# Last expert's final row tile: gather the output rows early, add on chip, and store plainly instead of scatter-adding

A Trainium2 kernel in raw Bass, reviewed for correctness before it was run.

## The reference

~~~python
import numpy as np
import jax
import jax.numpy as jnp
def _softmax(x, axis=-1):
    return jax.nn.softmax(x, axis=axis)
def _gelu(x):
    return jax.nn.gelu(x, approximate=True)
def _silu(x):
    return jax.nn.silu(x)
def _sigmoid(x):
    return jax.nn.sigmoid(x)
def _layernorm(x, axis=-1, eps=1e-05):
    m = jnp.mean(x, axis=axis, keepdims=True)
    v = jnp.var(x, axis=axis, keepdims=True)
    return (x - m) / jnp.sqrt(v + eps)
def _scatter_add(tgt, idx, src, axis=0):
    return tgt.at[idx].add(src)
def _segment_sum(src, seg, n):
    return jax.ops.segment_sum(src, seg, n)
kernel_name = 'mk_adaln_ffn_d1_seqx_r2_54912a'
def setup_inputs(seed: int=0):
    np.random.seed(seed)
    _w = jnp.asarray
    def _rec_inputs():
        import jax
        import jax.numpy as jnp
        _rk = jax.random.key(seed)
        x = -7.109e-05 + 0.9999 * jax.random.normal(jax.random.fold_in(_rk, 1), (8, 512, 512), jnp.float32)
        _lenS = 512 - jax.random.randint(jax.random.fold_in(_rk, 7), (8,), 0, max(1, 512 // 4) + 1, jnp.int32)
        _lenS2 = 512 - jax.random.randint(jax.random.fold_in(_rk, 8), (8,), 0, max(1, 512 // 4) + 1, jnp.int32)
        cond_512 = 0.0061147 + 1.02565 * jax.random.normal(jax.random.fold_in(_rk, 11), (8, 256), jnp.float32)
        return (x, cond_512)
    x, cond_512 = _rec_inputs()
    def _L0_cond_setup():
        import jax, jax.numpy as jnp
        import numpy as np
        W_DIM = 256
        CLAMP = 256.0
        key = jax.random.key(seed)
        ks = jax.random.split(key, 6)
        B, L, C = (8, 4096, 512)
        return {'x': jax.random.normal(ks[0], (B, L, C), dtype=jnp.float32), 'w': jax.random.normal(ks[1], (B, W_DIM), dtype=jnp.float32), 'weight': jax.random.normal(ks[2], (C, C), dtype=jnp.float32), 'bias': jax.random.normal(ks[3], (C,), dtype=jnp.float32), 'affine_w': jax.random.normal(ks[4], (C, W_DIM), dtype=jnp.float32), 'affine_b': jnp.ones((C,), dtype=jnp.float32)}
    _L0_cond_all = _L0_cond_setup()
    _L0_cond_in = {k: v for k, v in _L0_cond_all.items() if k in ('weight', 'bias', 'affine_w', 'affine_b')}
    del _L0_cond_all
    def _L0_ffn_setup():
        import jax, jax.numpy as jnp
        import numpy as np
        from math import ceil
        CAPACITY_FACTOR = 2.0
        MIN_CAPACITY = 4
        key = jax.random.key(seed)
        ks = jax.random.split(key, 4)
        B, S, D, Di, E = (4, 1024, 512, 2048, 8)
        x = jax.random.normal(ks[0], (B, S, D), dtype=jnp.float32)
        Wr = jax.random.normal(ks[1], (D, E), dtype=jnp.float32) * D ** (-0.5)
        W1 = jax.random.normal(ks[2], (E, D, Di), dtype=jnp.float32) * D ** (-0.5)
        b1 = jnp.zeros((E, Di), dtype=jnp.float32)
        W2 = jax.random.normal(ks[3], (E, Di, D), dtype=jnp.float32) * Di ** (-0.5)
        b2 = jnp.zeros((E, D), dtype=jnp.float32)
        return {'x': x, 'Wr': Wr, 'W1': W1, 'b1': b1, 'W2': W2, 'b2': b2}
    _L0_ffn_all = _L0_ffn_setup()
    _L0_ffn_in = {k: v for k, v in _L0_ffn_all.items() if k in ('Wr', 'W1', 'b1', 'W2', 'b2')}
    del _L0_ffn_all
    return {'x': x, 'cond_512': cond_512, 'L0_cond_weight': _L0_cond_in['weight'], 'L0_cond_bias': _L0_cond_in['bias'], 'L0_cond_affine_w': _L0_cond_in['affine_w'], 'L0_cond_affine_b': _L0_cond_in['affine_b'], 'L0_ffn_Wr': _L0_ffn_in['Wr'], 'L0_ffn_W1': _L0_ffn_in['W1'], 'L0_ffn_b1': _L0_ffn_in['b1'], 'L0_ffn_W2': _L0_ffn_in['W2'], 'L0_ffn_b2': _L0_ffn_in['b2']}
def reference(x, cond_512, L0_cond_weight, L0_cond_bias, L0_cond_affine_w, L0_cond_affine_b, L0_ffn_Wr, L0_ffn_W1, L0_ffn_b1, L0_ffn_W2, L0_ffn_b2):
    import jax
    import jax.numpy as jnp
    def _L0_cond_ref(x, w, weight, bias, affine_w, affine_b):
        import jax, jax.numpy as jnp
        import numpy as np
        W_DIM = 256
        CLAMP = 256.0
        B, L, C = x.shape
        gain = 1.0 / np.sqrt(W_DIM).astype(np.float32)
        styles = w @ (affine_w * gain).T + affine_b
        ws = weight[None, :, :] * styles[:, None, :]
        dcoefs = jax.lax.rsqrt(jnp.sum(ws * ws, axis=2) + 1e-08)
        xm = x * styles[:, None, :]
        y = jnp.einsum('blc,oc->blo', xm, weight)
        y = y * dcoefs[:, None, :]
        y = jnp.clip(y + bias, -CLAMP, CLAMP)
        return y
    def _L0_ffn_ref(x, Wr, W1, b1, W2, b2):
        import jax, jax.numpy as jnp
        import numpy as np
        from math import ceil
        CAPACITY_FACTOR = 2.0
        MIN_CAPACITY = 4
        B, S, D = x.shape
        E = Wr.shape[1]
        N = B * S
        k = max(MIN_CAPACITY, ceil(N * CAPACITY_FACTOR / E))
        xt = x.reshape(N, D)
        scores = jax.nn.softmax(xt @ Wr, axis=-1)
        G, idx = jax.lax.top_k(scores.T, k)
        X_in = xt[idx]
        h = jax.nn.gelu(jnp.einsum('ekd,edh->ekh', X_in, W1) + b1[:, None, :], approximate=False)
        X_e = jnp.einsum('ekh,ehd->ekd', h, W2) + b2[:, None, :]
        contrib = (G[..., None] * X_e).reshape(E * k, D)
        out = jnp.zeros((N, D), dtype=x.dtype).at[idx.reshape(-1)].add(contrib)
        return out.reshape(B, S, D)
    x = x + _L0_ffn_ref(_L0_cond_ref(x, cond_512, L0_cond_weight, L0_cond_bias, L0_cond_affine_w, L0_cond_affine_b), L0_ffn_Wr, L0_ffn_W1, L0_ffn_b1, L0_ffn_W2, L0_ffn_b2)
    return x
_drawn_inputs = setup_inputs
def setup_inputs(seed=0):
    import zlib
    import numpy as np
    out = dict(_drawn_inputs(seed))
    spreads = {'L0_cond_affine_b': (1.0, 0.2), 'L0_ffn_b1': (0.0, 0.272), 'L0_ffn_b2': (0.0, 0.1)}
    factors = {}
    for name, (base, spread) in spreads.items():
        noise = np.random.default_rng([zlib.crc32(name.encode()), seed]).standard_normal(out[name].shape)
        drawn = base * np.exp(spread * noise) if base else spread * noise
        out[name] = jnp.asarray(drawn.astype(out[name].dtype))
    for name, factor in factors.items():
        out[name] = (out[name] * factor).astype(out[name].dtype)
    return out
~~~

## The kernel before

This version passed the check below.

Parts that the change does not touch are left out, as marked.

~~~python
import concourse.bass as bass
from concourse import mybir
from contextlib import ExitStack
def adaln_moe_kernel(nc, x0T, xT, x, condT, WT, biasT, affWT, WrT, W1, b1T, W2, b2, out):
    f32 = mybir.dt.float32
    f32r = mybir.dt.float32r
    bf16 = mybir.dt.bfloat16
    i32 = mybir.dt.int32
    u32 = mybir.dt.uint32
    u16 = mybir.dt.uint16
    ALU = mybir.AluOpType
    ACT = mybir.ActivationFunctionType
    AX = mybir.AxisListType
    NB = 8
    NT = 32
    E = 8
    K = 1024
    NJ = 16
    NBLK = 2 * NJ
    NX = E - 1
    CLAMP = 256.0
    y_d = nc.dram_tensor("y_rows", (NT * 128, 1024), u16, kind="Internal").ap()
    tab_d = [nc.dram_tensor(f"slots{e}", (K, 2), i32, kind="Internal").ap() for e in range(2, E)]
    ctx = ExitStack()
    with ctx:
        def sb(name, shape, dt):
            return ctx.enter_context(nc.sbuf_tensor(name, shape, dt))
        def sem(name):
            return ctx.enter_context(nc.semaphore(name))
        KB = 1024
# ... lines 31 to 34 left out
        XT = at("XT", 0, [128, 7, 2, 2, 512], f32r)
        RG = at("RG", 56, [128, 2, 3584], f32r)
        RAW = at("RAW", 84, [128, 3, 4, 256], f32)
        ST = at("ST", 96, [128, 4, 256], f32)
        PU = at("PU", 100, [128, 4, 512], f32)
        H = at("H", 108, [128, 16, 1024], f32)
        XR = at("XR", 108, [128, 4, 1024], u16)
        XU = at("XU", 116, [128, 4, 8, 128], u16)
        XF = at("XF", 124, [128, 2, 512], f32)
# ... lines 44 to 46 left out
        WK = at("WK", 0, [128, 14, 2, 512], f32r)
        HK = at("HK", 108, [128, 16, 2, 512], f32r)
# ... lines 49 to 54 left out
        HS = at("HS", 148, [128, 3, 2, 512], f32r)
        HF = at("HF", 160, [128, 2, 512], f32)
        OB = at("OB", 164, [128, 4, 512], f32)
        BG0 = at("BG0", 132, [128, 4, 512], f32)
        XC = at("XC", 0, [128, 2, 2, 4, 512], f32r)
        YH = at("YH", 32, [128, 4, 512], f32r)
        YL = at("YL", 40, [128, 4, 512], f32r)
        WSQ = at("WSQ", 48, [128, 4, 512], f32)
        WHL = at("WHL", 56, [128, 2, 4, 512], f32r)
        YT = [at("YT0", 128, [128, 4, 512], f32), at("YT1", 136, [128, 4, 512], f32)]
        WTraw = at("WTraw", 144, [128, 4, 512], f32)[:, :, :]
        AWT = at("AWT", 152, [128, 2, 512], f32)[:, :, :]
        XB = [at(f"XB{i}", 156 + 8 * i, [128, 4, 512], f32)[:, :, :] for i in range(2)]
        B2 = sb("B2", [128, 2, 512], f32)
        RH = sb("RH", [128, 5, NT, 8], bf16)
        HM = sb("HM", [128, NT, 8], bf16)
        S = sb("S", [128, NT, E], f32)
        S2 = sb("S2", [128, 256], f32)
        slot = sb("slot", [128, NT, E], u32)
        VS = sb("VS", [128, NT, E, 2], i32)
        IG = sb("IG", [128, E - 2, 8, 2], u32)
        ident = sb("ident", [128, 128], f32)
        io128 = sb("io128", [128, 128], f32)
        BO = sb("BO", [128, 128], bf16)
        TRI = sb("TRI", [128, 128], bf16)
        b1 = sb("b1", [128, E * NJ], f32)
        idx = sb("idx", [128, 2, 8], u32)
        G = sb("G", [128, 2, 8], f32)
# ... lines 83 to 88 left out
        IR = sb("IR", [128, 128], f32r)
        RW = sb("RW", [128, 4, 2 * E], f32r)
        L1 = sb("L1", [2 * E, 512], f32)
        PS = sb("PS", [2 * E, E], f32)
        BOS = sb("BOS", [128, 128], bf16)
        KCB = sb("KCB", [128, 3], bf16)
# ... lines 95 to 106 left out
        SC = OB[:, :, :].rearrange("p c n -> p (c n)")
# ... lines 108 to 113 left out
        XW = XF[:, :, :].rearrange("p a n -> p (a n)")
# ... lines 115 to 136 left out
        TT = early([11, 8], i32)
        C0 = early([8], i32)
        CN = early([8, 8], i32)
# ... lines 140 to 146 left out
        ON = early([128], bf16)
        OS = early([128], bf16)
        DT = early([128], bf16)
# ... lines 150 to 155 left out
        OHT = OH0[:, :, :, :].rearrange("p q k n -> p q (k n)").rearrange("p q (n k) -> p q n k", k=8)
        V = sb("V", [128, 5, 2, NT], bf16)
# ... lines 158 to 160 left out
        PC, PB, PD, PA = 0, 1, 2, 3
        BBt = ctx.enter_context(nc.psum_tensor("BBt", [128, 4, 512], f32))
        Pt = ctx.enter_context(nc.psum_tensor("Pt", [128, 4, 512], f32))
        BB = [BBt[:, i, :] for i in range(4)]
        TB, IB = Pt[:, 0, :], Pt[:, 1, :]
        AB = [Pt[:, 2, :], Pt[:, 3, :]]
        def token(e, c):
            return idx[:, e, c:c + 1] if e < 2 else IG[:, e - 2, c, 0:1]
        def gate(e, c):
            return G[:, e, c:c + 1] if e < 2 else IG[:, e - 2, c, 1:2].bitcast(f32)
        YP = [WSQ[:, :, :].rearrange("p c n -> p (c n)").bitcast(u16).rearrange("p (t k n) -> p t k n", t=4, k=8),
# ... lines 172 to 178 left out
        def halves(n):
            return XF[:, n % 2, :].bitcast(u16).rearrange("p (n h) -> p n h", h=2)
        def x_block(t):
            return 6 + 2 * t
        def asf(ap):
            return ap.bitcast(f32)
        PROD = {1: (1, 1), 2: (2, 2), 3: (6, 0), 4: (0, 6), 5: (3, 4), 6: (4, 5), 7: (5, 3)}
        def wslot(g):
            return RG[:, g % 2, :].rearrange("p (l w n) -> p l w n", l=2, w=7)
        def w2slot(j):
            return RG[:, j % 2, 0:1024].rearrange("p (l n) -> p l n", l=2)
        def hslot(j):
            return RG[:, j % 2, 1024:3072].rearrange("p (l n) -> p l n", l=2)
        XFB = XF[:, :, :].rearrange("p a (b n) -> p (a b) n", b=2)
        P1C, U3 = PU[:, 0, :], PU[:, 1, :]
        def U2(g):
            return PU[:, 2 + g % 2, :]
        def hcol(t):
            return 512 + 128 * t if t < 4 else 128 * (t - 4)
        def wk(jj):
            j = jj % 16
            if jj < 16 * (NX - 1) or j >= 14:
                return w2slot(j)
            return WK[:, (2, 10, 6, 8, 12, 4, 0)[j // 2] + j % 2, :, :]
        def hk(j):
            return HK[:, j, 0, 0:256].rearrange("p (l n) -> p l n", l=2)
        def bg(n, t):
            return BGx[:, t, :] if n < NX - 1 else H[:, t, 512:1024]
        def ob(n, t):
            return OBx[:, t, :] if n < NX - 1 else H[:, 8 + t, 512:1024]
        def raw_released(eng, u):
            n, k = u // 16, u % 16
            if k < 8:
                eng.wait_ge(s_wlr, 8 * n + k + 1)
            else:
                eng.wait_ge(s_v2l, 16 * n + 2 * (k - 8) + 2)
        s_c = {n: sem(f"s_c_{n}") for n in ("aff", "cond", "small", "bias", "b1")}
        s_one = sem("s_one")
        s_wt = [sem(f"s_wt{c}") for c in range(4)]
        s_x0 = [sem(f"s_x0{c}") for c in range(4)]
        s_x = [sem(f"s_x{i}") for i in range(2)]
        s_id = sem("s_id")
        s_cst = sem("s_cst")
        s_sp = sem("s_sp")
        s_sty = sem("s_sty")
        s_wsq = sem("s_wsq")
        s_dp = sem("s_dp")
        s_dvv = sem("s_dvv")
        s_dsq = sem("s_dsq")
        s_dco = sem("s_dco")
        s_wth = sem("s_wth")
        s_wtl = sem("s_wtl")
        s_xmh = sem("s_xmh")
        s_xml = sem("s_xml")
        s_cp = sem("s_cp")
        s_ce = sem("s_ce")
        s_cl = sem("s_cl")
        s_yh = sem("s_yh")
        s_yl = sem("s_yl")
        s_wr = sem("s_wr")
        s_idr = sem("s_idr")
# ... lines 240 to 244 left out
        s_rt = [sem(f"s_rt{i}") for i in range(4)]
        s_rp = sem("s_rp")
        s_l1 = sem("s_l1")
        s_lt = sem("s_lt")
        s_xt = [sem(f"s_xt{i}") for i in range(4)]
        s_it = sem("s_it")
        s_il = sem("s_il")
        s_hm = sem("s_hm")
        s_yd = [sem(f"s_yd{i}") for i in range(4)]
        s_o0 = sem("s_o0")
        s_s2t = sem("s_s2t")
        s_cnt = sem("s_cnt")
        s_cnt0 = sem("s_cnt0")
        s_pc0 = sem("s_pc0")
        s_m0 = sem("s_m0")
        s_rk0 = sem("s_rk0")
        s_pc = sem("s_pc")
        s_rr = sem("s_rr")
        s_off = sem("s_off")
        s_slot = sem("s_slot")
        s_slt = sem("s_slt")
        s_V = sem("s_V")
        s_v = sem("s_v")
        s_p = sem("s_p")
        s_R = sem("s_R")
        s_oh = sem("s_oh")
        s_im = sem("s_im")
        s_imc = sem("s_imc")
        s_idx = sem("s_idx")
        s_vs = sem("s_vs")
        s_sl = sem("s_sl")
        s_tab = sem("s_tab")
        s_ig = sem("s_ig")
        s_raw1 = [sem(f"s_raw1{j}") for j in range(3)]
        s_raw2 = [sem(f"s_raw2{j}") for j in range(3)]
        s_raw = [sem(f"s_raw{j}") for j in range(3)]
        s_w1h = sem("s_w1h")
        s_w1l = sem("s_w1l")
        s_w2h = sem("s_w2h")
        s_w2l = sem("s_w2l")
        s_A = sem("s_A")
        s_B = sem("s_B")
        s_Bt = sem("s_Bt")
        s_g = sem("s_g")
        s_hl = sem("s_hl")
        s_ev = sem("s_ev")
        s_bg = sem("s_bg")
        s_ob = sem("s_ob")
        s_sc = sem("s_sc")
        s_sS = sem("s_sS")
        s_whr = sem("s_whr")
        s_whs = sem("s_whs")
        s_wlr = sem("s_wlr")
        s_wls = sem("s_wls")
        s_P = {i: sem(f"s_P{i}") for i in range(1, 8)}
        s_cp1 = sem("s_cp1")
        s_u2 = sem("s_u2")
        s_u3 = sem("s_u3")
        s_cc = sem("s_cc")
        s_c12 = sem("s_c12")
        s_gdb = sem("s_gdb")
# ... lines 306 to 308 left out
        s_hh = sem("s_hh")
        s_hlo = sem("s_hlo")
        s_Bc = sem("s_Bc")
        s_th = sem("s_th")
# ... lines 313 to 325 left out
        def _(eng):
# ... lines 327 to 388 left out
            def transposes(r):
# ... lines 390 to 393 left out
                if r >= 8 and (r - 8) % 8 == 0 and r > 8:
                    eng.wait_ge(s_hlo, 2 * (r - 8) - 16 + 4)
                eng.dma_start_transpose(XU[:, r % 4, :, :], XR[:, r % 4, :]).then_inc(s_xt[r % 4], 16)
            for r in range(4):
# ... lines 398 to 412 left out
            for u in range(3):
                load_raw(u)
            for n in range(NX):
                for k in range(16):
                    u = 16 * n + k
                    if u >= 3:
                        load_raw(u)
                    if k == 4 and n + 1 < NX:
                        eng.wait_ge(s_bg, 4 + 8 * n)
                        load_b2(n + 2)
                    if n + 1 < NX and k >= 13:
                        for q in ((0, 1, 2, 3), (4, 5), (6, 7))[k - 13]:
                            transposes(16 + 8 * n + q)
            for i in range(4):
                eng.wait_ge(s_yd[i], 16 * 8)
            eng.wait_ge(s_sc, 16 * (8 + 8 * NX))
        @block.gpsimd
        def _(eng):
# ... lines 431 to 479 left out
            def gather(r, e, c):
                if r >= 4:
                    eng.wait_ge(s_xt[r % 4], 16 * (r // 4))
                eng.indirect_dma_start(
                    XR[:, r % 4, :], None, y_d[:, :],
                    bass.IndirectOffsetOnAxis(token(e, c), 0)).then_inc(s_gat[r % 4], 16)
            def slot_rows(e):
                for t in range(NT):
                    eng.indirect_dma_start(
                        tab_d[e - 2][:, :], bass.IndirectOffsetOnAxis(slot[:, t, e:e + 1], 0),
                        VS[:, t, e, :], None, bounds_check=K - 1, oob_is_err=False).then_inc(s_tab, 16)
                eng.wait_ge(s_tab, 16 * NT * (e - 1))
                eng.dma_start(IG[:, e - 2, :, :],
                              tab_d[e - 2].rearrange("(c p) w -> p c w", c=8).bitcast(u32)).then_inc(s_ig, 16)
            def gather_pairs(n):
# ... lines 495 to 498 left out
                if n:
                    eng.wait_ge(s_hlo, 16 * n - 14)
                for m in range(4):
                    gather(8 + 8 * n + 2 * m, n + 1, 4 + m)
                    gather(9 + 8 * n + 2 * m, n + 1, m)
            def scatter(k, e, c, src):
                eng.wait_ge(s_ob, k + 1)
                eng.indirect_dma_start(
                    out[:, :], bass.IndirectOffsetOnAxis(token(e, c), 0),
                    src, None,
                    compute_op=ALU.add).then_inc(s_sc, 16)
            for i in range(4):
                eng.wait_ge(s_yd[i], 16 * 8)
            eng.wait_ge(s_idx, 1)
            for c in range(8):
                gather(c, 0, c)
            eng.tensor_copy(VS[:, :, :, 1].bitcast(f32), S[:, :, :]).then_inc(s_vs, 1)
            for i in range(4):
                eng.wait_ge(s_xt[i], 32)
            for q in range(4):
                eng.wait_ge(s_A, 8 + 2 * q)
                eng.dma_start(out[1024 * q:1024 * q + 1024, :], x[1024 * q:1024 * q + 1024, :]).then_inc(s_o0, 16)
            eng.wait_ge(s_o0, 64)
            for t in range(4):
                scatter(t, 0, t, OB[:, t, :])
            gather_pairs(0)
            eng.wait_ge(s_sc, 64)
            for t in range(4):
                scatter(4 + t, 0, 4 + t, OB[:, t, :])
            eng.wait_ge(s_vs, 1)
            eng.wait_ge(s_sl, 1)
            for n in range(NX):
                if n + 1 < NX:
                    slot_rows(n + 2)
                    gather_pairs(n + 1)
                eng.wait_ge(s_sc, 16 * (8 + 8 * n))
                for t in range(8):
                    scatter(8 + 8 * n + t, n + 1, t, ob(n, t))
        @block.scalar
        def _(eng):
            def xm_hi(b, cs):
                eng.wait_ge(s_x[b % 2], 16 * ((b + 1) // 2))
                if b >= 2:
                    eng.wait_ge(s_cp, 4 * (b - 1))
                for c in cs:
                    eng.activation(XC[:, b % 2, 0, c, :], XB[b % 2][:, c, :], ACT.Copy,
                                   scale=sty[:, c, b:b + 1]).then_inc(s_xmh, 1)
            def evac(b, o):
                eng.wait_ge(s_cp, 4 * b + o + 1)
                if b >= 2:
                    eng.wait_ge(s_yl, 4 * (b - 1))
                eng.activation(YT[b % 2][:, o, :], BB[o][:, :], ACT.Identity,
                               scale=dco[:, o, b:b + 1], bias=biasc[:, o:o + 1]).then_inc(s_ce, 1)
            def y_hi(b, c):
                if b and c == 0:
                    eng.wait_ge(s_rp, b)
                eng.wait_ge(s_cl, 4 * b + c + 1)
                eng.activation(YH[:, c, :], YT[b % 2][:, c, :], ACT.Copy).then_inc(s_yh, 1)
            def upper(b, c):
                if b >= 2 and c == 0:
                    for t in range(4):
                        eng.wait_ge(s_rt[t], 16 * (b - 1))
                eng.wait_ge(s_cl, 4 * b + c + 1)
                eng.activation(planes(b, 0, c), words(b, c)[:, :, :, 1], ACT.Copy).then_inc(s_pu, 1)
            def l1(b):
                eng.wait_ge(s_rp, b + 1)
                if b:
                    eng.wait_ge(s_lt, b)
# ... lines 567 to 628 left out
            def x_upper(r):
# ... lines 630 to 635 left out
                if r >= 16 and (r - 8) % 8 == 0:
                    eng.wait_ge(s_hlo, 2 * (r - 8) - 16 + 6)
                eng.activation(halves(r)[:, :, 1], XU[:, r % 4, 0:4, :].rearrange("p c n -> p (c n)"),
                               ACT.Copy).then_inc(s_it, 1)
# ... lines 640 to 687 left out
            def gelu_db(g):
                j = 2 * g + 1
                eng.wait_ge(s_cc, g + 1)
                if g % 8 == 3:
                    eng.wait_ge(s_sc, 16 * (8 + 8 * (g // 8)))
                eng.activation(H[:, j % 16, :].rearrange("p (a n) -> p a n", a=2), (Pt, BBt)[g % 2][:, PB:PD + 1, :],
                               ACT.Gelu, bias=hidden_bias(j)).then_inc(s_gdb, 1)
# ... lines 695 to 715 left out
            def tail_hi(j):
                eng.wait_ge(s_hlo, 16 * (NX - 1) + j + 1)
                eng.activation(hk(j)[:, 0, :], H[:, j, 384:512], ACT.Copy).then_inc(s_th, 1)
            def gated_bias(n, t):
                e = n + 1
                if t == 0:
# ... lines 722 to 724 left out
                    else:
                        eng.wait_ge(s_ig, 16 * (e - 1))
                eng.activation(bg(n, t), B2[:, e % 2, :], ACT.Copy, scale=gate(e, t)).then_inc(s_bg, 1)
            eng.wait_ge(s_cst, 5)
            eng.activation(gtab[:, :], gtab[:, :], ACT.Gelu)
# ... lines 730 to 760 left out
            for t in range(4):
                eng.activation(BG0[:, t, :], B2[:, 0, :], ACT.Copy, scale=G[:, 0, 4 + t:5 + t]).then_inc(s_bg, 1)
            for n in range(NX):
                for k in range(8):
                    g = 8 * n + k
# ... lines 766 to 777 left out
                for j in range(1, 16):
                    chunk_hi(16 * n + j)
                    if n + 1 < NX and j in (6, 8, 10, 12):
                        x_upper(16 + 8 * n + j - 6)
                        x_upper(17 + 8 * n + j - 6)
                    if n + 1 < NX and j in (7, 9, 11, 13):
                        xp_hi(4 * n + 4 + (j - 7) // 2)
                    if n == NX - 1:
                        tail_hi(j - 1)
                        if j >= 8:
                            gated_bias(n, j - 8)
                    elif j >= 14:
                        eng.wait_ge(s_hlo, 16 * n + 2 * j - 16)
                        for t in range(4):
                            gated_bias(n, 4 * (j - 14) + t)
                if n + 1 < NX:
                    hi_raw(8 * n + 8)
                    hi_S(8 * n + 8)
# ... lines 796 to 798 left out
        def _(eng):
# ... lines 800 to 806 left out
            def style(c):
                eng.wait_ge(s_sp, c + 1)
                eng.scalar_tensor_tensor(sty[:, c, :], (TB, IB, *AB)[c][:, 0:8], 1.0 / 16.0,
                                         affb[:, c:c + 1].broadcast_to([128, NB]), ALU.mult, ALU.add).then_inc(s_sty, 1)
            def xm_lo_chunk(b, c):
                eng.wait_ge(s_xmh, 4 * b + c + 1)
                eng.scalar_tensor_tensor(XC[:, b % 2, 1, c, :], XB[b % 2][:, c, :], sty[:, c, b:b + 1],
                                         asf(XC[:, b % 2, 0, c, :]), ALU.mult, ALU.subtract).then_inc(s_xml, 1)
            style(0)
            style(1)
            for c in range(4):
# ... lines 818 to 822 left out
                if c == 1:
                    style(3)
                    eng.wait_ge(s_sty, 4)
                    eng.tensor_tensor(sty2[:, :, :], sty[:, :, :], sty[:, :, :], ALU.mult).then_inc(s_sty, 1)
            def xm_lo(b, cs):
                eng.wait_ge(s_x[b % 2], 16 * ((b + 1) // 2))
# ... lines 829 to 833 left out
            link(eng.tensor_scalar(BO[:, :], Jm[:, :], 0.0, None, ALU.is_equal))
            link(eng.scalar_tensor_tensor(TRI[:, :], Jt[:, :], 128.0, BO[:, :], ALU.is_gt, ALU.mult))
            link(eng.tensor_scalar(BOS[:, :], BO[:, :], 2.0 ** 64, None, ALU.mult))
            eng.tensor_scalar(DT[:, :], Jt[:, :], 128.0, -1.0, ALU.is_lt, ALU.mult)
# ... lines 838 to 845 left out
            eng.wait_ge(s_dp, 16)
            eng.tensor_scalar(dv[:, :, :], Pt[:, :, 64:64 + NB], 1e-8, None, ALU.add).then_inc(s_dvv, 1)
            eng.wait_ge(s_dsq, 1)
            link(eng.reciprocal(dr[:, :, :], dsq[:, :, :]))
            link(eng.tensor_tensor(de[:, :, :], dv[:, :, :], dr[:, :, :], ALU.mult))
            link(eng.tensor_tensor(de[:, :, :], de[:, :, :], dr[:, :, :], ALU.mult))
            link(eng.tensor_scalar(de[:, :, :], de[:, :, :], -0.5, 1.5, ALU.mult, ALU.add))
            eng.tensor_tensor(dco[:, :, :], dr[:, :, :], de[:, :, :], ALU.mult).then_inc(s_dco, 1)
            def clip(b, o):
                eng.wait_ge(s_ce, 4 * b + o + 1)
# ... lines 856 to 867 left out
            def softmax(q):
# ... lines 869 to 875 left out
                eng.wait_ge(s_ex, q + 1)
                link(eng.tensor_reduce(sm[:, :], ex[:, :, :], AX.X, ALU.add))
                link(eng.reciprocal(rs[:, :], sm[:, :]))
                eng.tensor_tensor(S[:, 4 * q:4 * q + 4, :], ex[:, :, :],
                                  rs[:, :, None].broadcast_to([128, 4, E]), ALU.mult).then_inc(s_S, 1)
            for b in range(NB):
                clip(b, 0)
# ... lines 883 to 907 left out
            link(eng.tensor_reduce(lg[:, :, :], Pt[:, :, 16:16 + 2 * E].rearrange("p t (h e) -> p t e h", h=2), AX.X,
                                   ALU.add))
            link(eng.tensor_reduce(mx[:, :], lg[:, :, :], AX.X, ALU.max))
            eng.tensor_tensor(lg[:, :, :], lg[:, :, :], mx[:, :, None].broadcast_to([128, 4, E]),
                              ALU.subtract).then_inc(s_lg, 1)
            eng.wait_ge(s_ex, NB)
            link(eng.tensor_reduce(sm[:, :], ex[:, :, :], AX.X, ALU.add))
            link(eng.reciprocal(rs[:, :], sm[:, :]))
            last = eng.tensor_tensor(S0[:, NT - 4:NT], ex[:, :, 0], rs[:, :], ALU.mult)
            eng.tensor_tensor(S[:, NT - 4:NT, :], ex[:, :, :],
                              rs[:, :, None].broadcast_to([128, 4, E]), ALU.mult).then_inc(s_S, 1)
            link(last)
            C0f, CNf = C0[:, :].bitcast(f32), CN[:, :, :].bitcast(f32)
            for m in range(10):
                link(eng.tensor_tensor(ge0[:, :, :], S0[:, None, :].broadcast_to([128, 7, NT]),
                                       C0f[:, 1:8, None].broadcast_to([128, 7, NT]), ALU.is_ge))
                with nc.allow_low_precision(reason="counts up to 32 are exact"):
                    eng.tensor_reduce(cnt0[:, :], ge0[:, :, :], AX.X, ALU.add).then_inc(s_cnt0, 1)
                eng.tensor_tensor(CN[:, :, :], C0[:, :, None].broadcast_to([128, 8, 8]),
                                  TT[:, m + 1:m + 2, :].broadcast_to([128, 8, 8]), ALU.bitwise_or).then_inc(s_v, 1)
# ... lines 928 to 936 left out
            tot, rk = AB[1][:, 0:2 * NT], AB[1][:, 2 * NT:4 * NT]
            link(eng.tensor_tensor_scan(sc0[:, :], tot, sw0.rearrange("p k t -> p (k t)"), 0.0, ALU.add, ALU.add))
            link(eng.tensor_tensor(sw0[:, :, :].rearrange("p k t -> p (k t)"), sc0[:, :], rk, ALU.add))
            link(eng.tensor_tensor(sw0[:, :, :], sw0[:, :, :], mge[:, :, :], ALU.mult))
            link(eng.scalar_tensor_tensor(sl0[:, :], sw0[:, 0, :], -1.0, sw0[:, 1, :], ALU.add, ALU.add))
            eng.tensor_scalar(slo0[:, :], sl0[:, :], 127, None, ALU.bitwise_and)
            link(eng.tensor_scalar(shi0[:, :], sl0[:, :], 7, None, ALU.arith_shift_right))
# ... lines 944 to 952 left out
            def count(n):
                step = 1 << (28 - 2 * n)
                fine = step < 1 << 16
                for k in range(1, 4):
                    dst = (junk, sg, se)[k - 1]
                    last = eng.tensor_scalar(dst if fine else dst[:, 0:128].bitcast(bf16), S2[:, :] if fine else S2h, candf[:, k:k + 1], None, ALU.is_ge, ALU.add,
                                             accum_out=cnt[:, k - 1:k])
                last.then_inc(s_cnt, 1)
# ... lines 961 to 971 left out
            def ranks():
                for h in range(2):
                    q = slice(128 * h, 128 * h + 128)
                    eng.tensor_scalar(mg[:, q], S2[:, q], thr, None, ALU.is_gt, ALU.add, accum_out=r1[:, h:h + 1])
                    last = eng.tensor_scalar(me[:, q], S2[:, q], thr, None, ALU.is_equal, ALU.add,
                                             accum_out=r1[:, 2 + h:3 + h])
                last.then_inc(s_rr, 1)
                eng.wait_ge(s_rr, 1)
                for h in range(2):
                    q = slice(128 * h, 128 * h + 128)
                    eng.tensor_tensor_scan(sg[:, q], mg[:, q], mg[:, q], 0.0, ALU.add, ALU.max)
                    last = eng.tensor_tensor_scan(se[:, q], me[:, q], me[:, q], 0.0, ALU.add, ALU.max)
                link(last)
            def offsets():
                eng.wait_ge(s_off, 1)
                for h in range(2):
                    q = slice(128 * h, 128 * h + 128)
                    eng.scalar_tensor_tensor(sa[:, q], sg[:, q], IB[:, h:h + 1], mg[:, q], ALU.add, ALU.mult)
                    eng.scalar_tensor_tensor(sbq[:, q], se[:, q], IB[:, 2 + h:3 + h], me[:, q],
                                             ALU.add, ALU.mult).then_inc(s_slot, 1)
            def slots():
                eng.wait_ge(s_slt, 1)
# ... lines 994 to 1012 left out
            def build_rhs(e):
# ... lines 1014 to 1023 left out
                if e:
                    eng.tensor_tensor(RH[:, :, :, :], V[:, :, 1, :, None].broadcast_to([128, 5, NT, 8]),
                                      HM[:, None, :, :].broadcast_to([128, 5, NT, 8]), ALU.mult).then_inc(s_R, 1)
                else:
                    eng.tensor_tensor(RH0, V[:, :, 0:1, :].broadcast_to([128, 5, 8, NT]),
                                      HM0[:, None, :, :].broadcast_to([128, 5, 8, NT]), ALU.mult).then_inc(s_R, 1)
            def build_oh(e, q):
                if e:
# ... lines 1032 to 1036 left out
            def finish_idx(e):
                eng.wait_ge(s_im, 4 * e + 4)
                v = IB[:, 0:40].rearrange("p (v h) -> p h v", v=5)
                with nc.allow_low_precision(reason="token numbers below 4096 are exact"):
                    eng.tensor_reduce(idx[:, e, :], v[:, :, 0:2], AX.X, ALU.add).then_inc(s_idx, 1)
                eng.tensor_reduce(G[:, e, :], v[:, :, 2:5], AX.X, ALU.add).then_inc(s_imc, 1)
            build_rhs(0)
            for q in range(4):
# ... lines 1045 to 1054 left out
            def x_lower(r):
# ... lines 1056 to 1063 left out
                if r >= 16 and (r - 8) % 8 == 0:
                    eng.wait_ge(s_hlo, 2 * (r - 8) - 16 + 6)
                eng.tensor_copy(halves(r)[:, :, 0], XU[:, r % 4, 4:8, :].rearrange("p c n -> p (c n)")).then_inc(s_il, 1)
            def x_lo(n):
# ... lines 1068 to 1090 left out
            def sums(g):
# ... lines 1092 to 1099 left out
                first = chain[0]
                eng.tensor_tensor(ST[:, 0, :], r[:, 0, :], r[:, 1, :], ALU.add).then_inc(s_v, 1)
                eng.tensor_tensor(ST[:, 2, :], r[:, 0, :], r[:, 2, :], ALU.subtract)
                eng.wait_ge(s_v, first)
# ... lines 1104 to 1117 left out
            def u2(g):
                eng.wait_ge(s_cp1, g + 1)
                eng.wait_ge(s_P[6], g + 1)
                eng.tensor_tensor(U2(g), banks(g)[:, PB, :], P1C, ALU.add).then_inc(s_u2, 1)
            def u3(g):
                eng.wait_ge(s_P[7], g + 1)
                eng.tensor_tensor(U3, banks(g)[:, PB, :], P1C, ALU.add).then_inc(s_u3, 1)
            def c22_c21(g):
                eng.wait_ge(s_P[4], g + 1)
                eng.wait_ge(s_u3, g + 1)
                eng.tensor_tensor(banks(g)[:, PB:PD + 1, :], banks(g)[:, PC:PD + 1:2, :],
                                  U3[:, None, :].broadcast_to([128, 2, 512]), ALU.add).then_inc(s_cc, 1)
            def c12(g):
                eng.wait_ge(s_P[3], g + 1)
                eng.wait_ge(s_u2, g + 1)
                eng.tensor_tensor(banks(g)[:, PC, :], banks(g)[:, PC, :], U2(g), ALU.add).then_inc(s_c12, 1)
            def chunk_lo(jj):
                n, j = jj // 16, jj % 16
                u = 16 * n + 8 + j // 2
                eng.wait_ge(s_v2h, jj + 1)
                eng.tensor_tensor(wk(jj)[:, 1, :], RAW[:, u % 3, :, :].rearrange("p b n -> p (b n)")
                                  [:, 512 * (j % 2):512 * (j % 2) + 512], asf(wk(jj)[:, 0, :]),
                                  ALU.subtract).then_inc(s_v2l, 1)
                eng.wait_ge(s_hh, jj + 1)
                eng.tensor_tensor(hslot(j)[:, 1, :], H[:, j, :], asf(hslot(j)[:, 0, :]),
                                  ALU.subtract).then_inc(s_hlo, 1)
            def tail_lo(j):
                eng.wait_ge(s_th, j + 1)
                eng.tensor_tensor(hk(j)[:, 1, :], H[:, j, 384:512], asf(hk(j)[:, 0, :]),
                                  ALU.subtract).then_inc(s_tl, 1)
            def evac(n, t):
                e = n + 1
                eng.wait_ge(s_yt, 8 * n + t + 1)
                eng.wait_ge(s_bg, 4 + 8 * n + t + 1)
                eng.scalar_tensor_tensor(ob(n, t), (Pt, BBt)[t // 4][:, t % 4, :], gate(e, t),
                                         bg(n, t), ALU.mult, ALU.add).then_inc(s_ob, 1)
            def evac_add():
                eng.wait_ge(s_b2[0], 16)
                for t in range(4):
                    if t < 3:
                        eng.wait_ge(s_Bt, t + 1)
                    else:
                        eng.wait_ge(s_B, NJ)
                    eng.tensor_tensor(OB[:, t, :], BB[t][:, :], B2[:, 0, :], ALU.add).then_inc(s_ev, 1)
            def evac_mul(t):
                eng.wait_ge(s_imc, 1)
                eng.wait_ge(s_ev, t + 1)
                eng.tensor_scalar(OB[:, t, :], OB[:, t, :], G[:, 0, t:t + 1], None, ALU.mult).then_inc(s_ob, 1)
            def evac_second(t):
                if t == 0:
                    eng.wait_ge(s_sc, 64)
                if t < 3:
                    eng.wait_ge(s_Bt, 4 + t)
                else:
                    eng.wait_ge(s_B, NBLK)
                eng.wait_ge(s_bg, t + 1)
                eng.scalar_tensor_tensor(OB[:, t, :], BB[t][:, :], G[:, 0, 4 + t:5 + t], BG0[:, t, :],
                                         ALU.mult, ALU.add).then_inc(s_ob, 1)
            w1_lo(0)
            w1_lo(1)
            prepare()
            count(0)
            select(0)
            count(1)
            x_lower(0)
            for t in range(3):
# ... lines 1184 to 1223 left out
            for n in range(NX):
# ... lines 1225 to 1227 left out
                        lo_raw(g + 1)
                    u2(g)
                    if k:
                        c12(g - 1)
                    else:
                        sums(g + 1)
                        lo_raw(g + 1)
                    u3(g)
                    if k == 7:
                        chunk_lo(16 * n)
                    if k < 7:
                        lo_S(g + 1)
                    c22_c21(g)
                    if k < 6:
                        sums(g + 2)
                c12(8 * n + 7)
                for j in range(1, 16):
                    chunk_lo(16 * n + j)
                    if n + 1 < NX and j in (6, 8, 10, 12):
                        x_lower(16 + 8 * n + j - 6)
                        x_lower(17 + 8 * n + j - 6)
                        xp_sums(4 * n + 4 + (j - 6) // 2)
                    if n + 1 < NX and j in (7, 9, 11, 13):
                        xp_lo(4 * n + 4 + (j - 7) // 2)
                    if j == 14 and n + 1 < NX:
                        sums(8 * n + 8)
                    if n == NX - 1:
                        tail_lo(j - 1)
                if n == NX - 1:
                    tail_lo(15)
                if n + 1 < NX:
                    lo_raw(8 * n + 8)
                for t in range(4):
                    evac(n, t)
                if n + 1 < NX:
                    lo_S(8 * n + 8)
                for t in range(4, 8):
                    evac(n, t)
        @block.tensor
        def _(eng):
            mm = nc.tensor.matmul
            eng.wait_ge(s_one, 1)
            def busy(n):
                for k in range(n):
                    mm(BB[0][:, 0:128], ones[:, :], ones[:, :], start=True, stop=True)
            busy(34)
            def style(c):
                for k in range(2):
                    last = mm((TB, IB, *AB)[c][:, 0:8], AWT[:, k, 128 * c:128 * c + 128], cT[:, k, :],
                              start=(k == 0), stop=(k == 1))
                last.then_inc(s_sp, 1)
            def demod(o, c):
                if o == 0:
                    eng.wait_ge(s_wsq, c + 1)
                    if c == 0:
                        eng.wait_ge(s_sty, 5)
                mm((TB, IB, *AB)[o][:, 64:64 + NB], WSQ[:, c, 128 * o:128 * o + 128], sty2[:, c, :],
                   start=(c == 0), stop=(c == 3)).then_inc(s_dp, 1)
            def cond(b, o, cs):
                if b and cs[0] == 0:
                    eng.wait_ge(s_ce, 4 * (b - 1) + o + 1)
# ... lines 1289 to 1496 left out
            def P1(g):
# ... lines 1498 to 1500 left out
                elif g % 8 < 2:
                    eng.wait_ge(s_ob, 8 * n + 4 * (g % 8) + 4)
                else:
                    eng.wait_ge(s_gca, g - 1)
# ... lines 1505 to 1532 left out
            def chunk(jj, tiles):
# ... lines 1534 to 1536 left out
                eng.wait_ge(s_hh, jj + 1)
                eng.wait_ge(s_hlo, jj + 1)
                for t in tiles:
                    if j == 0 and t % 4 == 0:
# ... lines 1541 to 1545 left out
                    if j == 15:
                        last.then_inc(s_yt, 1)
                if j < 15 and t == (7 if n < NX - 1 else 6):
                    last.then_inc(s_Bc, 1)
            def last_tile(j):
                eng.wait_ge(s_tl, j + 1)
                for m, (a, d) in enumerate(((0, 0), (0, 1), (1, 0))):
                    last = mm(BBt[:, 3, :], hk(j)[:, a, :], wk(16 * (NX - 1) + j)[:, d, :],
                              start=(j == 0 and m == 0), stop=(j == 15 and m == 2))
                if j == 15:
# ... lines 1556 to 1598 left out
_OUT = (8, 512, 512)
def kernel(x, cond_512, L0_cond_weight, L0_cond_bias, L0_cond_affine_w, L0_cond_affine_b, L0_ffn_Wr,
# ... lines 1601 to 1628 left out
    args = {n: nc.dram_tensor(f"in_{n}", a.shape, f32, kind="ExternalInput").ap() for n, a in arrays.items()}
    out = nc.dram_tensor("out_0", (4096, 512), f32, kind="ExternalOutput").ap()
# ... lines 1631 to 1634 left out
~~~

## The change

The last scatter-add sits on the kernel's tail, where the DMA has to read each output row, add to it and write it back. For the last tile of the last expert, the rows already accumulated in `out` are gathered into SBUF while the second matmul still runs. The gated bias is folded into them, and the final evacuation adds the gated expert output. The tail is then a plain indirect store of finished rows, with two new semaphores, `s_ol` and `s_olb`, ordering gather, add and evacuation.

~~~diff
--- before.py
+++ after.py
@@ -205,8 +205,9 @@
         def bg(n, t):
             return BGx[:, t, :] if n < NX - 1 else H[:, t, 512:1024]
         def ob(n, t):
             return OBx[:, t, :] if n < NX - 1 else H[:, 8 + t, 512:1024]
+        OL = H[:, 7, 512:1024]
         def raw_released(eng, u):
             n, k = u // 16, u % 16
             if k < 8:
                 eng.wait_ge(s_wlr, 8 * n + k + 1)
@@ -271,8 +272,10 @@
         s_im = sem("s_im")
         s_imc = sem("s_imc")
         s_idx = sem("s_idx")
         s_vs = sem("s_vs")
+        s_ol = sem("s_ol")
+        s_olb = sem("s_olb")
         s_sl = sem("s_sl")
         s_tab = sem("s_tab")
         s_ig = sem("s_ig")
         s_raw1 = [sem(f"s_raw1{j}") for j in range(3)]
@@ -531,10 +534,19 @@
                 if n + 1 < NX:
                     slot_rows(n + 2)
                     gather_pairs(n + 1)
                 eng.wait_ge(s_sc, 16 * (8 + 8 * n))
+                if n == NX - 1:
+                    eng.wait_ge(s_hlo, 16 * n + 8)
+                    eng.indirect_dma_start(OL, None, out[:, :],
+                                           bass.IndirectOffsetOnAxis(token(n + 1, 7), 0)).then_inc(s_ol, 16)
                 for t in range(8):
-                    scatter(8 + 8 * n + t, n + 1, t, ob(n, t))
+                    if n < NX - 1 or t < 7:
+                        scatter(8 + 8 * n + t, n + 1, t, ob(n, t))
+                    else:
+                        eng.wait_ge(s_ob, 16 + 8 * n)
+                        eng.indirect_dma_start(out[:, :], bass.IndirectOffsetOnAxis(token(n + 1, t), 0),
+                                               ob(n, t), None).then_inc(s_sc, 16)
         @block.scalar
         def _(eng):
             def xm_hi(b, cs):
                 eng.wait_ge(s_x[b % 2], 16 * ((b + 1) // 2))
@@ -1148,10 +1160,14 @@
             def evac(n, t):
                 e = n + 1
                 eng.wait_ge(s_yt, 8 * n + t + 1)
                 eng.wait_ge(s_bg, 4 + 8 * n + t + 1)
+                add = bg(n, t)
+                if (n, t) == (NX - 1, 7):
+                    eng.wait_ge(s_olb, 1)
+                    add = OL
                 eng.scalar_tensor_tensor(ob(n, t), (Pt, BBt)[t // 4][:, t % 4, :], gate(e, t),
-                                         bg(n, t), ALU.mult, ALU.add).then_inc(s_ob, 1)
+                                         add, ALU.mult, ALU.add).then_inc(s_ob, 1)
             def evac_add():
                 eng.wait_ge(s_b2[0], 16)
                 for t in range(4):
                     if t < 3:
@@ -1254,8 +1270,11 @@
                     if n == NX - 1:
                         tail_lo(j - 1)
                 if n == NX - 1:
                     tail_lo(15)
+                    eng.wait_ge(s_ol, 16)
+                    eng.wait_ge(s_bg, 4 + 8 * NX)
+                    eng.tensor_tensor(OL, OL, bg(n, 7), ALU.add).then_inc(s_olb, 1)
                 if n + 1 < NX:
                     lo_raw(8 * n + 8)
                 for t in range(4):
                     evac(n, t)
~~~

## The check

The check is the build for the chip, then a run in the instruction-level simulator with its race detector on. The run must end, and the outputs must be finite and agree with the reference within bounds. The ways it can end:

A. it passes
B. a data race: two accesses to the same memory (SBUF, PSUM or DRAM) that nothing orders, a PSUM bank conflict among them
C. a semaphore race: a wait that different increments can meet, or an increment or clear that is not ordered with a wait and can change what the wait sees
D. deadlock or hang: instructions wait on each other for ever, whether the build finds the cycle, the simulator stops, or the run times out
E. NaN or inf turns up in an output or on the way
F. wrong values: finite, but they differ from the reference by more than the check allows
G. a read of memory that was never written or still holds another tile's data, or an access out of bounds
H. the build refuses the kernel: no space, an operand or instruction that the hardware rules do not allow, or a check of the builder such as low-precision accumulation
I. the chip stops the program with an error

## The review, before the run

Numbers first: NX = 7, so the changed trip is n = 6 (expert 7) and t = 7.

**OL buffer (least trust).** The change sets `OL = H[:, 7, 512:1024]`. For the last expert, `bg(n, t)` returns `H[:, t, 512:1024]`, so `bg(6, 7)` is also `H[:, 7, 512:1024]`. The two names cover the same bytes. `ob(6, t)` uses rows 8 to 15 and does not collide.

Two of the writers:
- The gpsimd gather `eng.indirect_dma_start(OL, None, out[:, :], ...)` is issued after `s_sc >= 896` and `s_hlo >= 104`. It signals `s_ol`.
- ScalarE's `gated_bias(n, j - 8)` at j = 15 writes `bg(6, 7)` and signals `s_bg`.

ScalarE never waits on `s_ol`. Before that write it runs `tail_hi(14)`, which waits for `s_hlo >= 111`. This proves only that chunk 14 was split. It puts the write after the gather's release condition and says nothing about the gather having landed.

The only `s_ol` wait is on VectorE, after `tail_lo(15)`. That call needs `s_th >= 16`, whose last increment follows `gated_bias(6, 7)` on ScalarE. No path runs from gather completion to the ScalarE write, or from that write to the gather's issue. This is an unordered write-write pair on SBUF.

**Values, if the race went unreported.** The gather is released around chunk 7 and the bias is written around chunk 15. Each intervening chunk is many matmuls, so the gather probably lands first and the activation overwrites it. `eng.tensor_tensor(OL, OL, bg(n, 7), ALU.add)` then computes twice the gated bias. The plain store replaces 128 rows of `out`, losing x and all earlier experts. In the other order it doubles the gathered rows and loses the bias. Both are wrong by far more than rounding.

**Gather against earlier use of H row 7.** `s_hlo >= 104` means `chunk_lo(103)` has read `H[:, 7, :]`. That step itself waited for `s_hh >= 104`, so the high-part read is done too. `tail_hi` reads columns 384:512 and `hk` occupies columns 0:256, both disjoint from OL. Safe.

**Gather against scatters on `out`.** `s_sc >= 16 * 56` covers every scatter through n = 5. The scatters for t = 0..6 wait for `s_ob` increments from `evac(6, t)`, which VectorE issues after `wait_ge(s_ol, 16)`. The gather's read is therefore finished first. Safe.

**Plain store against the seven adds.** They may be in flight together. Tokens within one expert's top-k are distinct, so the rows are disjoint, and the earlier version also kept eight scatters in flight. This has a small residual risk if a checker treats indirect accesses as the whole tensor.

**Counts.**
- `s_ob`: the store waits for 16 + 48 = 64, the same value `scatter(63, ...)` used.
- `s_sc`: 64 increments of 16 give 1024, matching sync's `16 * (8 + 8 * NX)`.
- `s_bg`: 4 + 56 = 60 is reached exactly by `gated_bias(6, 7)`.
- `s_ol` receives one increment of 16, and `s_olb` one increment of 1.

**Deadlock.** The gather needs `s_ob` up to 56 from expert 6's evacuation and `s_hlo` 104. Both come earlier in VectorE order than its `s_ol` wait. No cycle.

**Indices, shapes, dtypes.** `token(7, 7)` is `IG[:, 5, 7, 0:1]`; `slot_rows(7)` and `gather_pairs(6)` use that table one trip earlier. OL is [128, 512] f32, like a row of `out`. The final `scalar_tensor_tensor` has one PSUM tensor input and one SBUF input. `evac(6, 7)` waits for `s_olb`, which closes the same-engine read-after-write. Nothing is read unwritten.

The failure is the shared storage of OL and `bg(6, 7)`. With the race detector on, the unordered DMA and ScalarE writes should be reported before the output comparison.

Chances: A 3%, B 78%, C 2%, D 2%, E 1%, F 11%, G 1%, H 1%, I 1%.

Forecast: B.

## The result

The version failed with a data race.

~~~text
RaceCondition: Single-core race (core 0)
WRITE(H_54) without proper synchronization with prior op WRITE(H_54) that updates s_ol to 16, but this WRITE only waited on s_ol >= 0. The prior op is SDMA packets on SWDGE queue 0 (qPoolDynamic) engines 0,1,2,3,4,5,6,7,8,9,10,11,12,13,14,15 (#322 on engine 0).
Prior Instruction I-2154 :  PL DMACopy out=[dt.float32@H_54_set+7680:[[16384, 128], [1, 512]]] in=[dt.float32@out_0_set:[[512, 4096], [1, 512]], dt.uint32@IG_set+94:[[96, 128], [1, 1]], R[Pool_last_index_2152]] queue=qPoolDynamic mode=Copy oob_is_err=True cce_op=AluOpType.bypass single_packet=False ant_dge_precooked=False  update:S[s_ol]+=16
Current Instruction I-4813 : ACT Activation out=[dt.float32@H_54_set+7680:[[16384, 128], [1, 512]]] in=[dt.float32@B2_set+512:[[1024, 128], [1, 512]], 0, dt.float32@IG_set+95:[[96, 128], [1, 1]], 0] func=ActivationFunctionType.Copy  update:S[s_bg]++1
~~~

## The repair

A later version passed the same check. Against the failing version:

~~~diff
--- before.py
+++ after.py
@@ -200,19 +200,19 @@
             if jj < 16 * (NX - 1) or j >= 14:
                 return w2slot(j)
             return WK[:, (2, 10, 6, 8, 12, 4, 0)[j // 2] + j % 2, :, :]
         def hk(j):
             return HK[:, j, 0, 0:256].rearrange("p (l n) -> p l n", l=2)
         def bg(n, t):
             return BGx[:, t, :] if n < NX - 1 else H[:, t, 512:1024]
         def ob(n, t):
             return OBx[:, t, :] if n < NX - 1 else H[:, 8 + t, 512:1024]
-        OL = H[:, 7, 512:1024]
+        OL = PU[:, 0, :]
         def raw_released(eng, u):
             n, k = u // 16, u % 16
             if k < 8:
                 eng.wait_ge(s_wlr, 8 * n + k + 1)
             else:
                 eng.wait_ge(s_v2l, 16 * n + 2 * (k - 8) + 2)
         s_c = {n: sem(f"s_c_{n}") for n in ("aff", "cond", "small", "bias", "b1")}
         s_one = sem("s_one")
         s_wt = [sem(f"s_wt{c}") for c in range(4)]
@@ -530,19 +530,20 @@
                 scatter(4 + t, 0, 4 + t, OB[:, t, :])
             eng.wait_ge(s_vs, 1)
             eng.wait_ge(s_sl, 1)
             for n in range(NX):
                 if n + 1 < NX:
                     slot_rows(n + 2)
                     gather_pairs(n + 1)
                 eng.wait_ge(s_sc, 16 * (8 + 8 * n))
                 if n == NX - 1:
-                    eng.wait_ge(s_hlo, 16 * n + 8)
+                    eng.wait_ge(s_u2, 8 * NX)
+                    eng.wait_ge(s_u3, 8 * NX)
                     eng.indirect_dma_start(OL, None, out[:, :],
                                            bass.IndirectOffsetOnAxis(token(n + 1, 7), 0)).then_inc(s_ol, 16)
                 for t in range(8):
                     if n < NX - 1 or t < 7:
                         scatter(8 + 8 * n + t, n + 1, t, ob(n, t))
                     else:
                         eng.wait_ge(s_ob, 16 + 8 * n)
                         eng.indirect_dma_start(out[:, :], bass.IndirectOffsetOnAxis(token(n + 1, t), 0),
                                                ob(n, t), None).then_inc(s_sc, 16)
~~~

## Which parts matter

Each of these was run through the same check:

- only the part of the repair at lines 209 to 209 (from `OL = H[:, 7, 512:1024]`) of the failing version: passed the check
- only the part of the repair at lines 539 to 539 (from `eng.wait_ge(s_hlo, 16 * n + 8)`) of the failing version: failed with a data race ("RaceCondition: Single-core race (core 0) / READ(H_54) without proper synchronization with prior op WRITE(H_54) that updates s_ol to 16, but this READ only waited on s_ol >= 0. The prior op is SDMA packets on SWDGE queue 0 (qPoolDynamic) engines 0,1,2,3,4,5,6,7,8,9,10,11,12,13,14,15 (#322 on engine 0). / Prior Instruction I-2155 :  PL DMACopy out=[dt.float32@H_54_set+7680:[[16384, 128], [1, 512]]] in=[dt.float32@out_0_set:[[512, 4096], [1, 512]], dt.uint32@IG_set+94:[[96, 128], [1, 1]], R[Pool_last_index_2153]] queue=qPoolDynamic mode=Copy oob_is_err=True")

## Why

The fault is one region of SBUF given two owners at the same time. The change adds `OL = H[:, 7, 512:1024]`. For the last expert (n = 6, since NX = 7), `bg(n, t)` returns `H[:, t, 512:1024]`, so `bg(6, 7)` is the same 512 columns of the same row.

The message confirms this by arithmetic. Both instructions write `H_54_set+7680`, and 7 × 1024 + 512 = 7680.
- The DMA reads its row numbers from `IG_set+94`. That is `token(7, 7)`: 5 × 16 + 7 × 2 = 94.
- The activation takes its scale from `IG_set+95`, which is `gate(7, 7)`, and its input from `B2_set+512`, which is `B2[:, 1, :]`.

So the prior op is the new gather, and the current one is `gated_bias(6, 7)`, updating `s_bg`.

The order of events is as follows:
- On gpsimd, the gather issues after `eng.wait_ge(s_sc, 16 * (8 + 8 * n))` and `eng.wait_ge(s_hlo, 16 * n + 8)`, that is 896 and 104. It signals `s_ol` on completion.
- On ScalarE, at j = 15, `tail_hi(14)` waits for `s_hlo` ≥ 111, and then `gated_bias(6, 7)` writes the region. This bounds when chunks were split. It says nothing about the gather having landed.
- The only wait on `s_ol` is on VectorE, after `tail_lo(15)`.

The activation therefore "only waited on s_ol >= 0", and the detector stops there.

The missing order is only part of the fault. `eng.tensor_tensor(OL, OL, bg(n, 7), ALU.add)` needs the gathered rows and the gated bias to exist together, and here both operands are the same bytes. Making ScalarE wait for `s_ol` would order the two writes. The bias would then replace the gathered rows, and the add would give twice the bias. That variant would silence this report and still compute wrong rows (not run).

The line of the repair that cures it is `OL = PU[:, 0, :]`. Run alone, with the old `s_hlo` wait kept, it passed, output comparison included. The gather then writes storage apart from `bg(6, 7)` and no longer meets `gated_bias(6, 7)`.

`PU[:, 0, :]` is `P1C`, whose readers in the code shown are `u2` and `u3`. In VectorE order `u2(55)` and `u3(55)` both come before `chunk_lo(103)`, the instruction that brings `s_hlo` to 104. The old wait therefore already released the new storage.

The waits on `s_u2` and `s_u3` at `8 * NX` = 56 are not needed for the pass. They name the last readers of `P1C` directly and let the gather issue earlier. Whether that saves time is not shown.

Those waits alone, with OL still in H, failed with a READ of `H_54` unordered with the same gather. In the code, `chunk_lo` reads all of `H[:, j, :]`, and the gather could now overwrite row 7 before chunk 7's split. This supports the view that the `s_hlo` wait protected the earlier readers of row 7. The printed message does not include the reading instruction, so whether it was the high or the low split is not settled.

The rest of the change stayed in the version that passed: the plain final store, its `s_ob` count, and the two new semaphores.

## On a chip

Yes, the harm would be real: either order of the two writes leaves `OL` and `bg(6, 7)` holding the same values, so the last expert's final 128 rows would be stored wrong, with nothing in the code to raise an error. This rests on the code, and on the Trainium skill's page "DMA: Bandwidth & Descriptors", which gives a DMA's full completion count as the ordering an author has. No chip run is shown.

## The review in hindsight

The review was right, and one step decided it. It expanded `bg(n, t)` at n = 6, t = 7 and set the result beside `OL = H[:, 7, 512:1024]`, finding "The two names cover the same bytes." It then looked for a ScalarE wait on `s_ol` and found none. It also saw that `tail_hi(14)` with `s_hlo >= 111` proves only progress of the chunks. The pair it named, gpsimd gather against `gated_bias(6, 7)`, is the pair in the message.

Working out the values as well was useful. It shows that a missing wait was not the whole fault, and that separate storage was required.

Two of its safe findings gained support from the runs. Weakening the `s_hlo >= 104` condition produced a READ race on H, which fits its claim that this wait covered the readers of row 7. The small residual risk it left on the plain store running beside the seven scatter-adds did not materialise: the versions that passed keep that arrangement.

## What to carry to other kernels

When a change gives a new name to a slice of an existing buffer, expand every helper that returns a slice of that buffer at the exact trip where the new name is live, including branches taken only on the last trip. If two inputs of one instruction that must hold different values resolve to the same bytes, a wait is not the cure; one of them needs other storage. After moving a buffer, recheck that the old release wait still covers the last readers of the new place, and do not replace the release wait by one on the new place's readers without moving the buffer: that half of the repair alone raced here.
